# A change to a kernel

A Trainium2 kernel in raw Bass. Each change is traced through the code before it is run; then its result is given, and at the end why.

## The inputs

From the reference program:

~~~python
kernel_name = 'mk_macaron_d2_jaxref_r8_f7df9a'
~~~

The reference program's inputs, by name, type and shape:

~~~text
L0_attn_x: float32 [2, 1024, 256]
L0_attn_ln1_g: float32 [256]
L0_attn_ln1_b: float32 [256]
L0_attn_ln2_g: float32 [256]
L0_attn_ln2_b: float32 [256]
L0_attn_tm_decay: float32 [256]
L0_attn_tm_first: float32 [256]
L0_attn_tm_mk: float32 [1, 1, 256]
L0_attn_tm_mv: float32 [1, 1, 256]
L0_attn_tm_mr: float32 [1, 1, 256]
L0_attn_Wk: float32 [256, 256]
L0_attn_Wv: float32 [256, 256]
L0_attn_Wr: float32 [256, 256]
L0_attn_Wo: float32 [256, 256]
L0_attn_cm_mk: float32 [1, 1, 256]
L0_attn_cm_mr: float32 [1, 1, 256]
L0_attn_Wkey: float32 [1024, 256]
L0_attn_Wval: float32 [256, 1024]
L0_attn_Wcr: float32 [256, 256]
L0_ffn_gate_w: float32 [256, 8]
L0_ffn_w_gate: float32 [8, 256, 176]
L0_ffn_w_up: float32 [8, 256, 176]
L0_ffn_w_down: float32 [8, 176, 256]
L0_ffn_sw_gate: float32 [256, 352]
L0_ffn_sw_up: float32 [256, 352]
L0_ffn_sw_down: float32 [352, 256]
L1_attn_W_in: float32 [768, 256]
L1_attn_b_in: float32 [768]
L1_attn_W_out: float32 [256, 256]
L1_attn_b_out: float32 [256]
L1_ffn_gate_w: float32 [256, 32]
L1_ffn_wg: float32 [32, 256, 96]
L1_ffn_wu: float32 [32, 256, 96]
L1_ffn_wd: float32 [32, 96, 256]
L1_ffn_sg: float32 [256, 192]
L1_ffn_su: float32 [256, 192]
L1_ffn_sd: float32 [192, 256]
~~~

## The kernel

This version passes the check below. Parts that the changes do not touch are left out, as marked.

~~~python
import math
from contextlib import ExitStack
import concourse.bass as bass
from concourse import mybir
F32 = mybir.dt.float32
F32R = mybir.dt.float32r
I32 = mybir.dt.int32
ACT = mybir.ActivationFunctionType
ALU = mybir.AluOpType
AX = mybir.AxisListType
P = 128
D = 256
KD = D // P
BATCH, SEQ = 2, 1024
NTOK = BATCH * SEQ
BT = 512
NB = NTOK // BT
NT = BT // P
TT = NTOK // P
ST = SEQ // P
EPS = 1e-5
BIG = 16384.0
ROUND = 8388608.0
# ... lines 24 to 29 stand in the diff
        self.part = width // parts
        self.down_at = 2 * KD * width
        self.EW = self.down_at + parts * D
        self.TILES = (NTOK * top + experts * (P - 1)) // P
        self.PAIRS = -(-self.TILES // 2)
        self.ROWS = 2 * self.PAIRS * P
        self.NG = NT * top
        self.early = [min(self.PAIRS, (top * (t + 1) + experts) // 2) for t in range(TT)]
    def tiles_in(self, i):
        return min(2, self.TILES - 2 * i)
LY = [Layer(8, 2, 176, 2), Layer(32, 6, 96, 1)]
LAYER = [LY[0], LY[0], LY[1], LY[1]]
PAIR0 = [0, LY[0].PAIRS, 2 * LY[0].PAIRS, 2 * LY[0].PAIRS + LY[1].PAIRS]
GATHER0 = [0, NB * LY[0].NG, 2 * NB * LY[0].NG, 2 * NB * LY[0].NG + NB * LY[1].NG]
SH0, SH1 = 3, 2
CW0 = 3 * D
H1 = LY[1].H
EWS = 4 * H1 + D
HID = 8
SQW = KD * D
# ... lines 50 to 53 left out
WCOL = {"k1": 0, "k1p": 1, "k2": 2, "q1": 3, "q1p": 4, "q2": 5, "v1": 6, "v2": 7}
TAKEN = {"k1": 1, "k1p": 2, "q1": 3, "q1p": 4, "rn": 5, "v1": 6, "v2": 7}
class Chunk:
    def __init__(self, i, kind, f, b, c, n, bank, group, prods):
        self.i, self.kind, self.f, self.b, self.c, self.bank, self.group = i, kind, f, b, c, bank, group
        self.first, self.last = c == 0, c == n - 1
        self.prods = prods
        self.H = H1 if kind == "s1" else P
# ... lines 62 to 64 left out
        first = len(table)
# ... lines 66 to 81 left out
CH, RUN = chunk_table()
# ... lines 83 to 87 left out
def program(nc, x_in, w0s, w0e, wsq, wa0, w1, wsh1, win, wout, gate0, gate1, vecs, rope, bcol, brow, ident_in, tri_in, cvec_in, xd, yd, out):
    place = [32 * -(-nc.sbuf_base // 32)]
    def sb(name, shape, dt, at=None):
        size = 4
        for n in shape[1:]:
            size *= n
        if at is None:
            at = place[0]
            place[0] += 32 * -(-size // 32)
        return nc.alloc_sbuf_tensor_at(name, shape, dt, offset=at)
    def area(at):
        upto = [at]
        def inside(name, shape, dt):
            n = 4 * math.prod(shape[1:])
            at = upto[0]
            upto[0] += 32 * -(-n // 32)
            return sb(name, shape, dt, at)
        return inside, upto
    with ExitStack() as ctx:
        def sem(name):
            return ctx.enter_context(nc.semaphore(name))
# ... lines 109 to 139 left out
        st6 = sb("st6", [P, NT, 6], F32)
        rs = sb("rs", [P, 4, TT], F32)
# ... lines 142 to 151 stand in the diff
        r1_at = place[0]
        W0E = sb("W0E", [P, LY[0].E, LY[0].EW], F32)
        tb_at = place[0]
        xd_in = sb("xd_in", [P, X_RING, 2, D], F32)
# ... lines 156 to 161 stand in the diff
        G = sb("G", [P, G_RING, D], F32)
# ... lines 163 to 201 stand in the diff
        ring_at = upto[0]
        ring = inside("XHr", [P, 2, KD, BT], F32R)
        X2 = [sb(f"X2_{b}", [P, KD, BT], F32, (ring_at, tb_at)[b // 2] + b % 2 * KD * BT * 4) for b in range(NB)]
        assert upto[0] <= r1_at
        inside, upto = area(r1_at)
# ... lines 207 to 211 left out
        BCOL = inside("BCOL", [P, 8], F32)
# ... lines 213 to 222 left out
        XH[3, 1] = inside("XH3_1", [P, 2, KD, BT], F32R)
        assert upto[0] <= tb_end, (upto[0], tb_end)
        X32 = G[:, 0:4, :].rearrange("p (k a) d -> p k (a d)", k=KD)
        inside, upto = area(r1_at)
# ... lines 227 to 233 left out
        XH[3, 0] = ring
        XH[3, 2] = sb("XH3_2", [P, 2, KD, BT], F32R, qt_at - 2 * KD * BT * 4)
        XH[3, 3] = sb("XH3_3", [P, 2, KD, BT], F32R, qt_at)
        ps = ctx.enter_context(nc.psum_tensor("ps", [P, 8, BT], F32))
        YB, A_BANK, B_BANK = 0, 4, 6
        ROUTE, TURN2 = 4, 5
        TX, TGU, THT, TY = 0, 1, 3, 7
# ... lines 241 to 248 left out
        def down_bank(f, q):
            if f < 2:
                return TY
            return A_BANK + 1 if twofold(f, q) and q % 2 else 3
        S_of = {"s0": S0, "c": S0, "s1": S1}
        HL_of = {"s0": HL0, "c": HL0, "s1": HL1}
        def halves(ch):
            if ch.kind == "s0":
                at = lambda part, a, n: W0S[:, (2 * ch.c + part) * CW0 + a:(2 * ch.c + part) * CW0 + a + n]
# ... lines 258 to 260 left out
            if ch.kind == "s1":
                at = lambda part, a, n, h=P: WS1[0:h, (2 * ch.c + part) * EWS + a:(2 * ch.c + part) * EWS + a + n]
# ... lines 263 to 265 left out
            at = lambda part, a, n: WH[:, (2 * ch.c + part) * SQW + a:(2 * ch.c + part) * SQW + a + n]
# ... lines 267 to 270 left out
        def col(name, k):
            return vec[:, VCOL[name] + k:VCOL[name] + k + 1]
# ... lines 273 to 275 left out
        x_landed = [sem(f"x_landed{b}") for b in range(NB)]
# ... lines 277 to 294 stand in the diff
                self.zed = sem("rt_zed")
                self.score = sem("rt_score")
                self.mask = sem("rt_mask")
                self.ranked = sem("rt_ranked")
                self.slots = sem("rt_slots")
                self.ecol = sem("rt_ecol")
                self.erow = sem("rt_erow")
                self.emap = sem("rt_emap")
                self.wt = sem("rt_wt")
        class ChunkSems:
            def __init__(self):
                self.gu = sem("ck_gu")
                self.silu = sem("ck_silu")
                self.prod = sem("ck_prod")
                self.hi = sem("ck_hi")
                self.lo = sem("ck_lo")
                self.down = sem("ck_down")
                self.sum = sem("ck_sum")
        class TileSems:
# ... lines 314 to 324 stand in the diff
                self.sent = [sem(f"tl_sent{i}") for i in range(Y_RING)]
        class Mix0Sems:
            def __init__(self):
                self.aff1 = sem("a0_aff1")
                self.aff2 = sem("a0_aff2")
                self.dl1 = sem("a0_dl1")
                self.dl2 = sem("a0_dl2")
                self.mk = sem("a0_mk")
                self.mr = sem("a0_mr")
                self.mv = sem("a0_mv")
                self.pk = sem("a0_pk")
                self.pr = sem("a0_pr")
                self.pv = sem("a0_pv")
                self.po = sem("a0_po")
                self.kw = sem("a0_kw")
                self.sg = sem("a0_sg")
                self.narg = sem("a0_narg")
                self.ex = sem("a0_ex")
                self.wm = sem("a0_wm")
                self.xa = sem("a0_xa")
                self.ckm = sem("a0_ckm")
                self.crm = sem("a0_crm")
                self.psr = sem("a0_psr")
                self.sr = sem("a0_sr")
                self.xx = sem("a0_xx")
                self.edge = [sem("a0_edge1"), sem("a0_edge2")]
        class AttnSems:
            def __init__(self):
                self.made = sem("at_made")
                self.taken = sem("at_taken")
                self.krot = sem("at_krot")
                self.k2 = sem("at_k2")
                self.squares = sem("at_squares")
                self.std = sem("at_std")
                self.qrot = sem("at_qrot")
                self.q2 = sem("at_q2")
                self.wo = sem("at_wo")
                self.y = sem("at_y")
                self.add = sem("at_add")
                self.rn = sem("at_rn")
# ... lines 365 to 372 left out
        RT, CK, TL, A0, A1 = RouteSems(), ChunkSems(), TileSems(), Mix0Sems(), AttnSems()
        pieces = [(w0s[c], W0S, 2 * c * CW0, CW0) for c in range(SH0)] + [(wa0[h], WH, 2 * h * SQW, SQW) for h in range(HID)]
        SPLIT0, SPLIT1 = SH0, SH0 + HID
# ... lines 376 to 385 left out
        def _(sp):
# ... lines 387 to 389 left out
            for b in range(NB):
                sp.dma_start(XT[:, tiles_of(b), :], x_blocks[b]).then_inc(x_landed[b], 16)
                if b == 0:
                    sp.dma_start(rest[:, 0, 0:KD * 8], gate0).then_inc(raw_in, 16)
                    sp.dma_start(val[:, 0:2, :].rearrange("p a e -> p (a e)"), gate1).then_inc(raw_in, 16)
                    sp.dma_start(val[:, 2:6, :].rearrange("p a e -> p (a e)"), tri_in).then_inc(raw_in, 16)
            for i in range(SPLIT0):
                src, _, _, n = pieces[i]
                sp.dma_start(stage[:, i, 0:n], src).then_inc(raw_landed[i], 16)
# ... lines 399 to 410 stand in the diff
                behind = 6 if f < 2 else 7
                def send(q):
                    sp.wait_ge(TL.y, q + 1)
                    m = ly.tiles_in(q - q0)
                    sp.dma_start(pairs_of(yd[f // 2])[q - q0][:, 0:m], yo[:, q % Y_RING, 0:m]).then_inc(TL.sent[q % Y_RING], 16)
# ... lines 416 to 426 left out
                for q in range(q1 - behind, q1):
# ... lines 428 to 440 stand in the diff
            def next_weights(i):
# ... lines 442 to 455 stand in the diff
                    for dst, src in ((WIN, win), (COS, rope[0]), (SIN, rope[1]), (WOUT, wout), (BCOL, bcol), (BROW, brow)):
                        sp.dma_start(dst[:], src).then_inc(att_in, 16)
            sp.wait_ge(F_NORM[2].lo, NB)
            tiles(2, attention_weights)
            sp.wait_ge(CK.sum, GROUP["s", 3, 3] + 1)
# ... lines 461 to 466 left out
        def _(pool):
            def split(i, raw, dst, start, n):
                nc.gpsimd.tensor_scalar(dst[:, start:start + n], raw, 1.0, 0.0, ALU.mult, ALU.add).then_inc(hi_split, 1)
                pool.wait_ge(hi_split, i + 1)
                nc.gpsimd.tensor_tensor(dst[:, start + n:start + 2 * n], raw, dst[:, start:start + n].bitcast(F32),
                                        ALU.subtract).then_inc(w_ready, 1)
            def shared_weights(i):
                _, dst, start, n = pieces[i]
# ... lines 475 to 481 left out
            def inverse_lead(b):
                pool.wait_ge(T1_NORM.var, b + 1)
                power(lead[:, 2:4, :].rearrange("p a t -> p (a t)"), lead[:, 0:2, :].rearrange("p a t -> p (a t)"),
                      2 * NT).then_inc(T1_NORM.inv, 1)
            def scatter_tile(f, t):
# ... lines 487 to 493 stand in the diff
                for k in range(ly.K):
                    nc.gpsimd.indirect_dma_start(xd[f // 2][:, :], bass.IndirectOffsetOnAxis(ap=slot_of[:, t, k:k + 1], axis=0),
# ... lines 496 to 499 left out
            def gather(f, t):
                ly = LAYER[f]
                sent_upto(pool, PAIR0[f] + ly.early[t])
                for m in range(t * ly.K, (t + 1) * ly.K):
                    _, k, n = gather_of(f, m)
# ... lines 505 to 514 left out
            inverse(F_NORM[0], 3)
# ... lines 516 to 526 stand in the diff
                gather(0, t)
                if t == 4:
                    inverse_lead(0)
                if t == 7:
                    pool.wait_ge(A0.aff1, 1)
# ... lines 532 to 537 stand in the diff
                    inverse(T2_NORM, b2)
                if 0 <= b1 < NB:
                    pool.wait_ge(A0.aff1, b1 + 1)
# ... lines 541 to 546 stand in the diff
                    pool.wait_ge(A0.aff2, b2 + 1)
# ... lines 548 to 551 left out
                    difference(b2, 1, A0.dl2)
# ... lines 553 to 565 stand in the diff
                    inverse(F_NORM[2], t // NT)
# ... lines 567 to 585 left out
        def _(pe):
            mm = nc.tensor.matmul
# ... lines 588 to 593 left out
            def logits(f, b, bank):
# ... lines 595 to 602 left out
            def rank(f, b, bank):
                E = LAYER[f].E
# ... lines 605 to 610 left out
                upto = ps[:, bank, NT * E:(2 * NT - 1) * E].rearrange("p (t e) -> p t e", t=NT - 1)
# ... lines 612 to 614 left out
                mm(ps[:, bank, (2 * NT - 1) * E:2 * NT * E], ones, half(E), start=False, stop=True).then_inc(RT.ranked, 1)
            def expert_row(f, bank):
                pe.wait_ge(RT.ecol, f + 1)
# ... lines 618 to 625 stand in the diff
                    if ch.first:
                        pe.wait_ge(w_ready, SPLIT0 if ch.kind == "s0" else SPLIT2)
                    pe.wait_ge(F_NORM[ch.f].lo, ch.b + 1)
# ... lines 629 to 634 left out
                gate, up, _ = halves(ch)
# ... lines 636 to 642 left out
            def down(ch):
# ... lines 644 to 668 left out
            expert = {}
            def next_experts(f, q):
# ... lines 671 to 673 left out
                for r in range(4):
                    expert[2 * q + r] = pe.snap(regs[g][r], min_val=0, max_val=(LAYER[f].E - 1) * LAYER[f].EW)
# ... lines 676 to 686 stand in the diff
                                                       xd_in[:, q % X_RING, a, k * P:(k + 1) * P], ident[:, :])
                    last.then_inc(TL.turned, 1)
# ... lines 689 to 694 stand in the diff
                            last = nc.tensor.transpose(ps[0:ly.part, hth, n * P:(n + 1) * P],
                                                       hid[:, q % 2, a, c * ly.part:(c + 1) * ly.part], ident[:, :])
                    last.then_inc(TL.hturned, 1)
                def up(q):
# ... lines 699 to 705 stand in the diff
                        next_experts(f, q)
# ... lines 707 to 715 stand in the diff
                def down_rows(q):
# ... lines 717 to 722 stand in the diff
                                      flat[0:ly.part, bass.ds(expert[2 * q + a] + ly.down_at + c * D, D)],
                                      start=(c == 0), stop=(c == ly.parts - 1))
                    last.then_inc(TL.down, 1)
# ... lines 726 to 752 left out
            def first_prepare():
# ... lines 754 to 758 left out
                def first_logits(b):
# ... lines 760 to 762 left out
                    E = LY[0].E
# ... lines 764 to 804 left out
            def route_logits(b):
                pe.wait_ge(F_NORM[2].hi, b + 1)
                E = LY[1].E
# ... lines 808 to 863 left out
            def mixing():
# ... lines 865 to 871 left out
                for s in range(1, STAGES):
# ... lines 873 to 875 left out
                    for j in range(max(8, len(chunks))):
# ... lines 877 to 913 left out
                        if j == 7 and t2:
                            if nn and t1:
                                pe.wait_ge(RT.zed, NB + n + 1)
                            else:
# ... lines 918 to 923 stand in the diff
                    if d == SH0 + 1:
# ... lines 925 to 978 left out
            def logits_of(b):
                pe.wait_ge(F_NORM[3].hi, b + 1)
                E = LY[1].E
# ... lines 982 to 1053 left out
        def _(act):
# ... lines 1055 to 1058 left out
            def rows(norm, b, src):
                act.wait_ge(norm.scale, b + 1)
                for a in range(NT):
                    t = b * NT + a
                    fn(xnt[:, t, :], src[:, a, :], ACT.Identity, bias=rs[:, 2, t:t + 1], scale=rs[:, 1, t:t + 1]).then_inc(norm.rows, 1)
# ... lines 1064 to 1066 left out
            def score(f, b, bank):
                E = LAYER[f].E
# ... lines 1069 to 1079 left out
            def hidden(ch):
# ... lines 1081 to 1086 left out
                fn(HL_of[ch.kind][0:ch.H, 0, ch.i % 2, :], S_of[ch.kind][0:ch.H, ch.i % 2, :], ACT.Copy).then_inc(CK.hi, 1)
            def shared(f, b):
                chunks = RUN["s", f, b][0]
                for i, ch in enumerate(chunks):
                    silu(ch)
# ... lines 1092 to 1097 stand in the diff
                    rows(F_NORM[0], b, XT[:, tiles_of(b), :])
                def plain(b):
                    act.wait_ge(F_NORM[0].turned, b + 1)
                    fn(XP[b][:, :, :], ps[:, B_BANK:B_BANK + 2, :], ACT.Copy).then_inc(F_NORM[0].hi, 1)
# ... lines 1102 to 1124 left out
                for k in range(1, len(chunks)):
                    chunk(k)
                    if k == 1:
# ... lines 1128 to 1133 stand in the diff
            def route_plain(b):
                act.wait_ge(F_NORM[2].turned, b + 1)
                fn(X2[b][:, :, :], ps[:, TURN2:TURN2 + 2, :], ACT.Copy).then_inc(F_NORM[2].hi, 1)
            def route_split(b):
                act.wait_ge(F_NORM[2].hi, b + 1)
# ... lines 1139 to 1169 left out
            def tiles(f, beside=None, between=None):
                ly = LAYER[f]
                q0, q1 = PAIR0[f], PAIR0[f] + ly.PAIRS
                hth = THT if f < 2 else 2
                def turned(q):
                    act.wait_ge(TL.turned, q + 1)
# ... lines 1176 to 1188 stand in the diff
                        act.wait_ge(TL.hturned, q - 1)
                    m = ly.tiles_in(q - q0)
# ... lines 1191 to 1197 left out
                for q in range(q0, q1):
                    if q + 1 < q1:
                        turned(q + 1)
                    if f < 2:
                        if q > q0:
                            hturned(q - 1)
# ... lines 1204 to 1209 stand in the diff
                            hturned(q - 1)
# ... lines 1211 to 1216 stand in the diff
                    act.wait_ge(A0.xx, b - 1)
                for a in range(first, end):
                    t = b * NT + a
                    fn(XA[:, b % 2, a, :], XT[:, t, :], ACT.Identity, bias=lead[:, 4, a:a + 1], scale=lead[:, 2, a:a + 1])
                    fn(xnt[:, t, :], XT[:, t, :], ACT.Identity, bias=lead[:, 5, a:a + 1], scale=lead[:, 3, a:a + 1]).then_inc(T1_NORM.rows, 1)
            def affine(norm, b, which, gain, shift, bank, free, done):
# ... lines 1223 to 1230 left out
                for k in range(KD):
                    last = fn(Hb[which][:, k, 1:BT + 1], ps[:, bank + k, :], ACT.Identity, bias=col(shift, k), scale=col(gain, k))
                last.then_inc(done, 1)
            def first_values(b1):
# ... lines 1235 to 1249 stand in the diff
                if i == 15:
                    affine(T1_NORM, 0, 0, "ln1_g", "ln1_b", A_BANK, A0.mv, A0.aff1)
# ... lines 1252 to 1256 left out
            def mixing():
# ... lines 1258 to 1299 left out
                for d, ch in enumerate(DRAIN):
# ... lines 1301 to 1305 left out
                    if d == 2:
                        rows(F_NORM[1], NB - 1, XT[:, tiles_of(NB - 1), :])
                    if d == 3:
# ... lines 1309 to 1314 stand in the diff
                act.wait_ge(AT_NORM.turned, b + 1)
                if b >= 2:
                    A1.ready(act, b - 2, "v2")
                fn(XF[:, b % 2], ps[:, bank:bank + 2, :], ACT.Copy).then_inc(AT_NORM.hi, 1)
# ... lines 1319 to 1327 left out
            def keys(g):
                bank = lambda name: (len(SETS) * (g % 2) + SETS.index(name)) % 4
                col = lambda name: BCOL[:, WCOL[name]:WCOL[name] + 1]
# ... lines 1331 to 1355 left out
            def window():
# ... lines 1357 to 1385 left out
                for b in range(NB):
# ... lines 1387 to 1393 stand in the diff
            tiles(1, route_beside, route_between)
# ... lines 1395 to 1399 left out
        def _(dve):
            tt, ts, stt, copy = nc.vector.tensor_tensor, nc.vector.tensor_scalar, nc.vector.scalar_tensor_tensor, nc.vector.tensor_copy
            class Steps:
                def __init__(self):
                    self.n = 0
                def do(self, ins):
                    self.n += 1
                    ins.then_inc(dv, 1)
                def sync(self):
                    dve.wait_ge(dv, self.n)
# ... lines 1410 to 1448 left out
            def zed(f, b, bank):
                E = LAYER[f].E
# ... lines 1451 to 1495 left out
            def slots(f, b, bank):
                ly = LAYER[f]
                E = ly.E
# ... lines 1499 to 1574 left out
            def weight_pair(f, b, k):
                ly = LAYER[f]
                E, K = ly.E, ly.K
# ... lines 1578 to 1632 left out
            def tiles(f, per_pair, after, beside=None, ahead=None, between=None):
                ly = LAYER[f]
                q0, q1 = PAIR0[f], PAIR0[f] + ly.PAIRS
                lag = 1 if f < 2 else 2
                done = [0]
                def gated(q):
# ... lines 1639 to 1645 left out
                    tt(hid[:, q % 2, 0:m, 0:ly.H], hid[:, q % 2, 0:m, 0:ly.H], src, ALU.mult).then_inc(TL.hid, 1)
                def rows(q):
                    dve.wait_ge(TL.down, q + 1)
                    if q >= Y_RING:
# ... lines 1650 to 1662 stand in the diff
                    rounds = ly.K // 2
                    if f >= 2 and 2 <= q - q0 < 2 + NB * rounds:
                        n = q - q0 - 2
                        weight_pair(f, n // rounds, 2 * (n % rounds))
                    for _ in range(per_pair):
                        m = done[0]
                        if m < NB * ly.NG and q - q0 >= ly.early[m // ly.K] + after:
                            gathered(f, m)
# ... lines 1671 to 1678 stand in the diff
                def first_stats(b):
# ... lines 1680 to 1778 left out
            def keys_and_gates(b1):
# ... lines 1780 to 1785 left out
                mix(M[1], 0, "tm_mr").then_inc(A0.mr, 1)
            def values(b1):
                dve.wait_ge(A0.pk, b1 + 1)
# ... lines 1789 to 1804 stand in the diff
                stt(rows, ps[:, A_BANK:A_BANK + 2, :].rearrange("p a n -> p (a n)"), 0.5, rows, ALU.mult, ALU.add).then_inc(A0.xa, 1)
                dve.wait_ge(A0.xa, b1 + 1)
            def lead_in(i):
                if i == 11:
                    dve.wait_ge(g_used, GATHER0[0] + LY[0].NG)
                    lead_stats(0)
# ... lines 1811 to 1817 stand in the diff
                    lead_stats(1)
# ... lines 1819 to 1830 left out
            def mixing():
                stream, summed = [], []
                def finished(lag):
                    while len(summed) > lag:
                        ch = summed.pop(0)
                        if ch.last:
                            finish(ch)
# ... lines 1838 to 2071 left out
def expert_table(gate, up, down, ly):
    import numpy as np
    E, H = ly.E, ly.H
    gu = np.concatenate([gate, up], axis=2).reshape(E, KD, P, 2 * H).transpose(0, 2, 1, 3).reshape(E, P, KD * 2 * H)
# ... lines 2076 to 2092 left out
    w1 = np.ascontiguousarray(routed.reshape(E1 // 4, 4, P, EW1).transpose(0, 2, 1, 3).reshape(E1 // 4, P, 4 * EW1))
# ... lines 2094 to 2096 left out
    wsq = np.ascontiguousarray(np.concatenate([by_k(g(n).T) for n in ("Wk", "Wv", "Wr", "Wo", "Wcr")], axis=1))
    wa0 = np.ascontiguousarray(np.stack([np.concatenate([by_k(g("Wkey").T[:, cut(j)]), g("Wval").T[cut(j)]], axis=1) for j in range(HID)]))
    pair = np.arange(P) ^ 1
    first, second = np.arange(P), P + np.arange(P)
# ... lines 2101 to 2105 left out
    flat = lambda v: v.reshape(-1, P).T
# ... lines 2107 to 2123 left out
    xd = [nc.dram_tensor(f"xd{i}", (LY[i].ROWS, D), F32).ap() for i in range(2)]
    yd = [nc.dram_tensor(f"yd{i}", (LY[i].ROWS, D), F32).ap() for i in range(2)]
    program(nc, xd=xd, yd=yd, out=out, **aps)
    r = run_bass_kernel_spmd(nc, [arrays], core_ids=[0])
    return r.results[0]["out"].reshape(BATCH, SEQ, D)
~~~

## The check

Each version is built for the chip and then run in the instruction-level simulator with its race detector on. The run must end, and the outputs must be finite and agree with the reference within bounds. A version can fail by a data race, a semaphore race, a deadlock, NaN or inf, wrong values, a read of memory that it has not written, or a refusal by the build. The simulator fills memory that was never written with NaN and refuses most reads of bytes that still belong to an earlier tile.

## Change 1, to the kernel above

~~~diff
--- before.py
+++ after.py
@@ -24,6 +24,7 @@
 FAR = 4194304.0
 X_RING, Y_RING, G_RING = 4, 3, 8
 LAG = 2
+HALVED = (0, 1)
 class Layer:
     def __init__(self, experts, top, width, parts):
         self.E, self.K, self.H, self.parts = experts, top, width, parts
@@ -142,10 +143,13 @@
         lead = sb("lead", [P, 6, NT], F32)
         apart = sb("apart", [P, KD, 2], F32)
         XT = sb("XT", [P, TT, D], F32)
+        xnt_at = place[0]
         xnt = sb("xnt", [P, TT, D], F32)
         w_at = place[0]
         W0S = sb("W0S", [P, SH0 * 2 * CW0], F32R)
+        wsq_at = place[0]
         WSQ = sb("WSQ", [P, 5 * SQW], F32)
+        wh_at = place[0]
         WH = sb("WH", [P, HID * 2 * SQW], F32R)
         r2_at = place[0]
         place[0] += 38912
@@ -156,6 +160,7 @@
         xT = sb("xT", [P, 2, 2, KD, P], F32)
         s_at = place[0]
         hid = sb("hid", [P, 2, 2, LY[0].H], F32)
+        ht_at = place[0]
         hT = sb("hT", [P, 2, 4, P], F32)
         yo = sb("yo", [P, Y_RING, 2, D], F32)
         tb_end = place[0]
@@ -163,39 +168,51 @@
         assert place[0] <= nc.sbuf_usable_end, (place[0], nc.sbuf_usable_end)
         stage = sb("stage", [P, 3, CW0], F32, tb_at)
         xt_at = tb_at + 4 * X_RING * 2 * D
-        raw_wa = [sb("raw_wa0", [P, SQW], F32, tb_at + 4 * 3 * CW0)]
-        assert tb_at + 4 * (3 * CW0 + SQW) <= s_at
-        inside, upto = area(r2_at + NB * 4 * KD * BT * 2)
-        raw_wa += [inside(f"raw_wa{i}", [P, SQW], F32) for i in range(1, 4)]
-        assert upto[0] <= r1_at
-        raw_wa += [G[:, 2 * i:2 * i + 2, :].rearrange("p a d -> p (a d)") for i in range(4)]
+        hi_end = wh_at + 4 * LY[0].E * LY[0].EW
+        W0H = sb("W0H", [P, LY[0].E, LY[0].EW], F32R, wh_at)
+        W0L = sb("W0L", [P, LY[0].E, LY[0].EW], F32R, r1_at)
         inside, upto = area(s_at)
         S0 = inside("S0", [P, 2, BT], F32)
         HL0 = inside("HL0", [P, 2, 2, BT], F32R)
         assert upto[0] <= tb_end
         SR = sb("SR", [P, 2, NT, D], F32, tb_at)
         inside, upto = area(r2_at)
-        XA = inside("XA", [P, 2, NT, D], F32)
-        kw_at = upto[0]
         KW = inside("KW", [P, KD, BT], F32)
         Tm = inside("Tm", [P, KD, BT], F32)
+        xa_at = upto[0]
+        assert hi_end <= xa_at
+        XA = inside("XA", [P, 2, NT, D], F32)
+        sg_at = upto[0]
         SG = inside("SG", [P, KD, BT], F32)
         Hb = [inside("Hb0", [P, KD, BT + 1], F32)]
+        dl_at = upto[0]
         Dl = inside("Dl", [P, KD, BT], F32)
         M = [inside(f"M{i}", [P, KD, BT], F32) for i in range(2)] + [sb("M2", [P, KD, BT], F32, xt_at)]
         assert upto[0] <= r1_at, (upto[0], r1_at)
+        inside, upto = area(xnt_at + 2 * NT * D * 4)
+        KW0 = inside("KW0", [P, KD, BT], F32)
+        Tm0 = inside("Tm0", [P, KD, BT], F32)
+        assert upto[0] <= w_at
         XH, XP = {}, {}
         for b in range(NB):
             XH[0, b] = sb(f"XH0_{b}", [P, 2, KD, BT], F32R, r2_at + b * 8192)
             XP[b] = sb(f"XP{b}", [P, KD, BT], F32, r2_at + b * 8192 + 4096)
         inside, upto = area(r1_at)
         OPC = [inside(f"OPC{i}", [P, 2, KD, BT], F32R) for i in range(2)]
-        XH[1, 0] = inside("XH1_0", [P, 2, KD, BT], F32R)
-        XH[1, 1] = inside("XH1_1", [P, 2, KD, BT], F32R)
+        raw_wa = [inside(f"raw_wa{i}", [P, SQW], F32) for i in range(HID)]
         Hb.append(inside("Hb1", [P, KD, BT + 1], F32))
         assert upto[0] <= tb_at
-        XH[1, 2] = sb("XH1_2", [P, 2, KD, BT], F32R, kw_at)
-        XH[1, 3] = sb("XH1_3", [P, 2, KD, BT], F32R, r2_at)
+        XH[1, 0] = sb("XH1_0", [P, 2, KD, BT], F32R, tb_end)
+        XH[1, 1] = sb("XH1_1", [P, 2, KD, BT], F32R, sg_at)
+        XH[1, 2] = sb("XH1_2", [P, 2, KD, BT], F32R, xa_at)
+        XH[1, 3] = sb("XH1_3", [P, 2, KD, BT], F32R, dl_at)
+        halves_at = wh_at - 2 * 4 * 4 * KD * P
+        assert halves_at >= wsq_at and halves_at >= w_at + 2 * 4 * 4 * LY[1].EW
+        xTh = sb("xTh", [P, 2, 2, KD, P], F32R, xt_at)
+        hTh = sb("hTh", [P, 2, 4, P], F32R, ht_at)
+        xTl = [sb("xTl0", [P, 2, 2, KD, P], F32R, xa_at + 4 * NT * D), sb("xTl1", [P, 2, 2, KD, P], F32R, halves_at)]
+        hTl = [[sb("hTl0_0", [P, 4, P], F32R, hi_end), sb("hTl0_1", [P, 4, P], F32R, wh_at - 4 * SQW)],
+               [sb(f"hTl1_{i}", [P, 4, P], F32R, halves_at + 4096 + 2048 * i) for i in range(2)]]
         inside, upto = area(w_at)
         WE = inside("WE", [P, LY[1].E * LY[1].EW], F32)
         WS1 = inside("WS1", [P, SH1 * 2 * EWS], F32R)
@@ -277,18 +294,22 @@
         raw_landed = [sem(f"raw_landed{i}") for i in range(SH0)]
         wa_in, x_split = sem("wa_in"), sem("x_split")
         hi_split, w_ready = sem("hi_split"), sem("w_ready")
+        ew_hi, ew_lo = sem("ew_hi"), sem("ew_lo")
         w0e_in, wsq_in, w1_in, sh1_in, att_in = sem("w0e_in"), sem("wsq_in"), sem("w1_in"), sem("sh1_in"), sem("att_in")
-        filled = [sem("filled0"), sem("filled1")]
+        filled = sem("filled")
         scattered = [sem(f"scattered{f}") for f in range(4)]
         g_landed = [sem(f"g_landed{i}") for i in range(G_RING)]
         g_used, out_sent, dv = sem("g_used"), sem("out_sent"), sem("dv")
         class NormSems:
-            def __init__(self, name):
+            def __init__(self, name, parts=("hi", "lo")):
                 self.var, self.inv, self.scale = sem(name + "_var"), sem(name + "_inv"), sem(name + "_scale")
                 self.rows, self.turned = sem(name + "_rows"), sem(name + "_turned")
-                self.hi, self.lo = sem(name + "_hi"), sem(name + "_lo")
+                if "hi" in parts:
+                    self.hi = sem(name + "_hi")
+                if "lo" in parts:
+                    self.lo = sem(name + "_lo")
         F_NORM = [NormSems(f"nf{f}") for f in range(4)]
-        T1_NORM, T2_NORM, AT_NORM = NormSems("nt1"), NormSems("nt2"), NormSems("nat")
+        T1_NORM, T2_NORM, AT_NORM = NormSems("nt1", ()), NormSems("nt2"), NormSems("nat", ("hi",))
         class RouteSems:
             def __init__(self):
                 self.logits = sem("rt_logits")
@@ -314,11 +335,13 @@
             def __init__(self):
                 self.turned = sem("tl_turned")
                 self.xT = sem("tl_xT")
+                self.xlo = sem("tl_xlo")
                 self.gu = sem("tl_gu")
                 self.silu = sem("tl_silu")
                 self.hid = sem("tl_hid")
                 self.hturned = sem("tl_hturned")
                 self.hT = sem("tl_hT")
+                self.hlo = sem("tl_hlo")
                 self.down = sem("tl_down")
                 self.y = sem("tl_y")
                 self.landed = [sem(f"tl_landed{i}") for i in range(X_RING)]
@@ -399,12 +422,10 @@
             rows, left = NTOK, LY[0].ROWS
             while left:
                 n = min(rows, left)
-                sp.dma_start(xd[0][LY[0].ROWS - left:LY[0].ROWS - left + n], x_in[0:n]).then_inc(filled[0], 16)
+                sp.dma_start(xd[0][LY[0].ROWS - left:LY[0].ROWS - left + n], x_in[0:n]).then_inc(filled, 16)
                 left -= n
             sp.dma_start(W0E[:], w0e).then_inc(w0e_in, 16)
-            for i in range(SPLIT0, SPLIT1):
-                sp.dma_start(raw_wa[i - SPLIT0][:, :], pieces[i][0]).then_inc(wa_in, 16)
-            sp.dma_start(WSQ[:], wsq).then_inc(wsq_in, 16)
+            sp.dma_start(WSQ[:, 0:4 * SQW], wsq[:, 0:4 * SQW]).then_inc(wsq_in, 16)
             def tiles(f, between=None):
                 ly = LAYER[f]
                 q0, q1 = PAIR0[f], PAIR0[f] + ly.PAIRS
@@ -428,13 +449,14 @@
                     send(q)
             sp.wait_ge(w_ready, SPLIT0)
             tiles(0)
+            sp.wait_ge(TL.down, PAIR0[1])
+            for i in range(SPLIT0, SPLIT1):
+                sp.dma_start(raw_wa[i - SPLIT0][:, :], pieces[i][0]).then_inc(wa_in, 16)
+            sp.dma_start(WSQ[:, 4 * SQW:5 * SQW], wsq[:, 4 * SQW:5 * SQW]).then_inc(wsq_in, 16)
             sp.wait_ge(g_used, GATHER0[1])
             for r in range(LY[1].ROWS // NTOK):
-                sp.dma_start(xd[1][r * NTOK:(r + 1) * NTOK], x_in).then_inc(filled[1], 16)
+                sp.dma_start(xd[1][r * NTOK:(r + 1) * NTOK], x_in).then_inc(filled, 16)
             sp.wait_ge(CK.gu, RUN["c", 3][0][-1].i + 1)
-            sp.wait_ge(CK.gu, RUN["s", 1, 1][0][-1].i + 1)
-            sp.wait_ge(F_NORM[1].lo, 2)
-            sp.wait_ge(RT.logits, 4 + 2)
             sp.wait_ge(A0.crm, NB)
             sp.dma_start(W0E[:], w0e).then_inc(w0e_in, 16)
             sp.wait_ge(CK.sum, GROUP["c", 3] + 1)
@@ -442,14 +464,17 @@
                 if i == 1:
                     sp.wait_ge(CK.sum, GROUP["s", 1, 3] + 1)
                     sp.wait_ge(RT.logits, 4 + 4)
-                if i % 2 == 1 and i < 17:
-                    g = i // 2
-                    n = 4 * LY[1].EW
-                    sp.dma_start(WE[:, g * n:(g + 1) * n], w1[g]).then_inc(w1_in, 16)
+                if i in (1, 3, 5):
+                    expert_group((0, 1, 7)[i // 2])
+            def expert_group(g):
+                n = 4 * LY[1].EW
+                sp.dma_start(WE[:, g * n:(g + 1) * n], w1[g]).then_inc(w1_in, 16)
             tiles(1, next_weights)
             sp.wait_ge(TL.y, PAIR0[2])
             for c in range(SH1):
                 sp.dma_start(stage1[:, c, :], wsh1[c]).then_inc(sh1_in, 16)
+            for g in range(2, 7):
+                expert_group(g)
             def attention_weights(i):
                 if i == 3:
                     sp.wait_ge(CK.sum, GROUP["s", 2, 3] + 1)
@@ -487,7 +512,7 @@
                 ly = LAYER[f]
                 b = t // NT
                 if t == 0 and f % 2 == 0:
-                    pool.wait_ge(filled[f // 2], 16 * (-(-ly.ROWS // NTOK)))
+                    pool.wait_ge(filled, 16 * sum(-(-LY[l].ROWS // NTOK) for l in range(f // 2 + 1)))
                 if t % NT == 0:
                     pool.wait_ge(RT.slots, NB * f + b + 1)
                     pool.wait_ge(F_NORM[f].rows, NT * (b + 1))
@@ -516,11 +541,15 @@
             shared_weights(2)
             for b in range(NB):
                 scatter(0, b)
-            pool.wait_ge(wa_in, 16 * HID)
-            for i in range(SPLIT0, SPLIT1):
-                _, dst, start, n = pieces[i]
-                split(i, raw_wa[i - SPLIT0][:, :], dst, start, n)
-            pool.wait_ge(w_ready, SPLIT1)
+            def expert_low(l, e):
+                pool.wait_ge(ew_hi, LY[0].E * l + e + 1)
+                nc.gpsimd.tensor_tensor(W0L[:, e, :], W0E[:, e, :], W0H[:, e, :].bitcast(F32), ALU.subtract).then_inc(ew_lo, 1)
+            for e in range(LY[0].E):
+                expert_low(0, e)
+            def channel_weights(h):
+                pool.wait_ge(wa_in, 16 * HID)
+                _, dst, start, n = pieces[SPLIT0 + h]
+                split(SPLIT0 + h, raw_wa[h][:, :], dst, start, n)
             def difference(b, which, done):
                 nc.gpsimd.tensor_tensor(Dl[:, :, :], Hb[which][:, :, 1:BT + 1], Hb[which][:, :, 0:BT], ALU.subtract).then_inc(done, 1)
             for t in range(TT):
@@ -532,6 +561,8 @@
                     difference(0, 0, A0.dl1)
                 if t == 9:
                     inverse_lead(1)
+            for h in range(3):
+                channel_weights(h)
             for s in range(1, STAGES):
                 b1, b2, n, r = s, s - 1, s - 3, s - 4
                 if 0 <= b2 < NB:
@@ -541,6 +572,9 @@
                     if b1 >= 2:
                         pool.wait_ge(A0.crm, b1 - 1)
                     difference(b1, 0, A0.dl1)
+                if s == 1:
+                    channel_weights(3)
+                    channel_weights(4)
                 if 0 <= n < NB:
                     inverse(F_NORM[1], n)
                 if 0 <= b2 < NB:
@@ -553,13 +587,20 @@
                     pool.wait_ge(T2_NORM.rows, NT * (b2 + 1))
                     pool.wait_ge(A0.xa, b2 + 1)
                     nc.gpsimd.tensor_tensor(XT[:, tiles_of(b2), :], XT[:, tiles_of(b2), :], XA[:, b2 % 2], ALU.add).then_inc(A0.xx, 1)
+                if s == 1:
+                    for h in range(5, HID):
+                        channel_weights(h)
                 if b1 + 1 < NB:
                     inverse_lead(b1 + 1)
                 if 0 <= r < NB:
                     scatter(1, r)
             inverse(F_NORM[1], NB - 1)
+            for e in range(6):
+                expert_low(1, e)
             for b in range(STAGES - 4, NB):
                 scatter(1, b)
+            for e in range(6, LY[0].E):
+                expert_low(1, e)
             for t in range(10):
                 gather(1, t)
                 if t in (3, 7):
@@ -618,8 +659,8 @@
                 mm(ps[0:1, bank, 0:P], ecol[:, 13:14], ident[:, :], start=True, stop=True).then_inc(RT.erow, 1)
             def gate_up(ch, ahead):
                 if ch.kind == "c":
-                    if ch.first:
-                        pe.wait_ge(w_ready, SPLIT1)
+                    if ch.b == 0:
+                        pe.wait_ge(w_ready, SPLIT0 + ch.c + 1)
                     pe.wait_ge(T2_NORM.lo, ch.b + 1)
                     x = OPC[ch.b % 2]
                 else:
@@ -676,11 +717,15 @@
             def tiles(f, beside=None, ahead=None, between=None):
                 ly = LAYER[f]
                 q0, q1 = PAIR0[f], PAIR0[f] + ly.PAIRS
-                flat = W0E[:, :, :].rearrange("p e n -> p (e n)") if f < 2 else WE[:, :]
+                flat = WE[:, :]
+                whole = lambda w: w[:, :, :].rearrange("p e n -> p (e n)")
+                flat_hi, flat_lo = whole(W0H), whole(W0L)
                 hth = THT if f < 2 else 2
                 def turned(q):
                     pe.wait_ge(TL.landed[q % X_RING], 16 * (q // X_RING + 1))
                     pe.wait_ge(TL.xT, q)
+                    if f in HALVED:
+                        pe.wait_ge(TL.xlo, q)
                     for a in range(ly.tiles_in(q - q0)):
                         for k in range(KD):
                             last = nc.tensor.transpose(ps[:, TX, (2 * a + k) * P:(2 * a + k + 1) * P],
@@ -689,6 +734,8 @@
                 def hturned(q):
                     pe.wait_ge(TL.hid, q + 1)
                     pe.wait_ge(TL.hT, q)
+                    if f in HALVED:
+                        pe.wait_ge(TL.hlo, q)
                     for a in range(ly.tiles_in(q - q0)):
                         for c in range(ly.parts):
                             n = a * ly.parts + c
@@ -699,7 +746,7 @@
                     i = q - q0
                     if i == 0:
                         if f < 2:
-                            pe.wait_ge(w0e_in, 16 * (f + 1))
+                            pe.wait_ge(ew_lo, ly.E * (f + 1))
                         else:
                             pe.wait_ge(w1_in, 16 * 8)
                     if i % 2 == 0:
@@ -707,9 +754,20 @@
                     pe.wait_ge(TL.xT, q + 1)
                     pe.wait_ge(TL.hid, freed(f, q))
                     bank = up_bank(f, q)
+                    if f in HALVED:
+                        pe.wait_ge(TL.xlo, q + 1)
+                        for a in range(ly.tiles_in(i)):
+                            for k in range(KD):
+                                at = bass.ds(expert[2 * q + a] + k * 2 * ly.H, 2 * ly.H)
+                                dst = ps[:, bank + a, 0:2 * ly.H]
+                                mm(dst, xTh[:, q % 2, a, k, :], flat_hi[:, at], start=(k == 0), stop=False)
+                                mm(dst, xTh[:, q % 2, a, k, :], flat_lo[:, at], start=False, stop=False)
+                                last = mm(dst, xTl[f][:, q % 2, a, k, :], flat_hi[:, at], start=False, stop=(k == KD - 1))
+                        last.then_inc(TL.gu, 1)
+                        return
                     for a in range(ly.tiles_in(i)):
                         for k in range(KD):
-                            dst = ps[:, bank + a, 0:2 * ly.H] if f < 2 else ps[:, bank, a * 2 * ly.H:(a + 1) * 2 * ly.H]
+                            dst = ps[:, bank, a * 2 * ly.H:(a + 1) * 2 * ly.H]
                             last = mm(dst, xT[:, q % 2, a, k, :], flat[:, bass.ds(expert[2 * q + a] + k * 2 * ly.H, 2 * ly.H)],
                                       start=(k == 0), stop=(k == KD - 1))
                     last.then_inc(TL.gu, 1)
@@ -717,6 +775,17 @@
                     pe.wait_ge(TL.hT, q + 1)
                     pe.wait_ge(TL.y, freed(f, q))
                     ty = down_bank(f, q)
+                    if f in HALVED:
+                        pe.wait_ge(TL.hlo, q + 1)
+                        for a in range(ly.tiles_in(q - q0)):
+                            for c in range(ly.parts):
+                                at = bass.ds(expert[2 * q + a] + ly.down_at + c * D, D)
+                                dst, n = ps[:, ty, a * D:(a + 1) * D], a * ly.parts + c
+                                mm(dst, hTh[0:ly.part, q % 2, n, :], flat_hi[0:ly.part, at], start=(c == 0), stop=False)
+                                mm(dst, hTh[0:ly.part, q % 2, n, :], flat_lo[0:ly.part, at], start=False, stop=False)
+                                last = mm(dst, hTl[f][q % 2][0:ly.part, n, :], flat_hi[0:ly.part, at], start=False, stop=(c == ly.parts - 1))
+                        last.then_inc(TL.down, 1)
+                        return
                     for a in range(ly.tiles_in(q - q0)):
                         for c in range(ly.parts):
                             last = mm(ps[:, ty, a * D:(a + 1) * D], hT[0:ly.part, q % 2, a * ly.parts + c, :],
@@ -918,6 +987,7 @@
                                 pe.wait_ge(A0.aff2, b2 + 1)
                             if rr:
                                 pe.wait_ge(RT.slots, NB + r + 1)
+                            pe.wait_ge(wsq_in, 32)
                             to_rows(b2, WCR, M[2], A0.psr, A0.crm, B_BANK)
                         lagging(LAG)
                 for d, ch in enumerate(DRAIN):
@@ -1092,6 +1162,14 @@
                     if i:
                         hidden(chunks[i - 1])
                 hidden(chunks[-1])
+            def expert_high(l, e):
+                if e == 0:
+                    act.wait_ge(w0e_in, 16 * (l + 1))
+                    if l == 1:
+                        act.wait_ge(CK.down, RUN["c", NB - 1][0][-1].i + 1)
+                if l == 0 and e == 6:
+                    act.wait_ge(CK.gu, RUN["s", 0, 0][0][-1].i + 1)
+                fn(W0H[:, e, :], W0E[:, e, :], ACT.Copy).then_inc(ew_hi, 1)
             def first_prepare():
                 chunks = [ch for b in range(NB) for ch in RUN["s", 0, b][0]]
                 def normed(b):
@@ -1128,6 +1206,8 @@
                         split_high(2)
                     if k == 4:
                         split_high(3)
+                    if 3 <= k < 3 + LY[0].E:
+                        expert_high(0, k - 3)
                 hidden(chunks[-1])
             def routed_rows(b):
                 rows(F_NORM[2], b, XT[:, tiles_of(b), :])
@@ -1176,13 +1256,21 @@
                     if q >= 2:
                         act.wait_ge(TL.gu, q - 1)
                     m = ly.tiles_in(q - q0)
-                    fn(xT[:, q % 2, 0:m].rearrange("p a k t -> p (a k t)"), ps[:, TX, 0:m * D], ACT.Copy).then_inc(TL.xT, 1)
+                    rows_at = xTh if f in HALVED else xT
+                    fn(rows_at[:, q % 2, 0:m].rearrange("p a k t -> p (a k t)"), ps[:, TX, 0:m * D], ACT.Copy).then_inc(TL.xT, 1)
                 def hturned(q):
                     act.wait_ge(TL.hturned, q + 1)
                     if q >= 2:
                         act.wait_ge(TL.down, q - 1)
                     n_h = ly.tiles_in(q - q0) * ly.parts * P
-                    fn(hT[0:ly.part, q % 2].rearrange("p a t -> p (a t)")[:, 0:n_h], ps[0:ly.part, hth, 0:n_h], ACT.Copy).then_inc(TL.hT, 1)
+                    rows_at = hTh if f in HALVED else hT
+                    fn(rows_at[0:ly.part, q % 2].rearrange("p a t -> p (a t)")[:, 0:n_h], ps[0:ly.part, hth, 0:n_h], ACT.Copy).then_inc(TL.hT, 1)
+                def finished(q):
+                    act.wait_ge(TL.down, q + 1)
+                    if q >= Y_RING:
+                        act.wait_ge(TL.sent[q % Y_RING], 16 * (q // Y_RING))
+                    m = ly.tiles_in(q - q0)
+                    fn(yo[:, q % Y_RING, 0:m].rearrange("p a d -> p (a d)"), ps[:, down_bank(f, q), 0:m * D], ACT.Copy).then_inc(TL.y, 1)
                 def gate(q):
                     act.wait_ge(TL.gu, q + 1)
                     if q >= 2:
@@ -1204,6 +1292,8 @@
                         if between:
                             between(q - q0)
                         gate(q)
+                        if q > q0:
+                            finished(q - 1)
                     else:
                         gate(q)
                         if q > q0:
@@ -1211,6 +1301,8 @@
                     if beside:
                         beside(q - q0)
                 hturned(q1 - 1)
+                if f in HALVED:
+                    finished(q1 - 1)
             def lead_rows(b, first=0, end=NT):
                 act.wait_ge(T1_NORM.scale, b + 1)
                 if b >= 2:
@@ -1235,15 +1327,17 @@
                 act.wait_ge(A0.pk, b1 + 1)
                 if b1:
                     act.wait_ge(A0.wm, b1)
+                kw = KW if b1 else KW0
                 for k in range(KD):
-                    last = fn(KW[:, k, :], ps[:, A_BANK + k, :], ACT.Identity, bias=col("tm_first", k))
+                    last = fn(kw[:, k, :], ps[:, A_BANK + k, :], ACT.Identity, bias=col("tm_first", k))
                 last.then_inc(A0.kw, 1)
             def powers(b1):
                 act.wait_ge(A0.pr, b1 + 1)
                 fn(SG[:, :, :], ps[:, A_BANK:A_BANK + 2, :], ACT.Tanh, scale=0.5).then_inc(A0.sg, 1)
                 act.wait_ge(A0.narg, b1 + 1)
-                fn(KW[:, :, :], Tm[:, :, :], ACT.Exp, scale=-1.0)
-                fn(Tm[:, :, :], Tm[:, :, :], ACT.Exp).then_inc(A0.ex, 1)
+                kw, tm = (KW, Tm) if b1 else (KW0, Tm0)
+                fn(kw[:, :, :], tm[:, :, :], ACT.Exp, scale=-1.0)
+                fn(tm[:, :, :], tm[:, :, :], ACT.Exp).then_inc(A0.ex, 1)
             def lead_in(i):
                 if i in (13, 14):
                     lead_rows(0, 2 * (i - 13), 2 * (i - 12))
@@ -1309,6 +1403,8 @@
                         high(1, NB - 1, A_BANK)
                     if d == 5:
                         score(1, NB - 1, A_BANK)
+                    if 3 <= d < 3 + LY[0].E:
+                        expert_high(1, d - 3)
                 for ch in stream:
                     hidden(ch)
             def flipped(b, bank):
@@ -1387,7 +1483,6 @@
                     shared(3, b)
             act.wait_ge(consts_ready, 1)
             first_prepare()
-            act.wait_ge(w_ready, SPLIT0 + 1)
             tiles(0, lead_in)
             lead_out()
             mixing()
@@ -1650,13 +1745,34 @@
                         dve.wait_ge(TL.sent[q % Y_RING], 16 * (q // Y_RING))
                     m = ly.tiles_in(q - q0)
                     copy(yo[:, q % Y_RING, 0:m].rearrange("p a d -> p (a d)"), ps[:, down_bank(f, q), 0:m * D]).then_inc(TL.y, 1)
+                def x_low(q):
+                    dve.wait_ge(TL.xT, q + 1)
+                    if q >= 2:
+                        dve.wait_ge(TL.gu, q - 1)
+                    m = ly.tiles_in(q - q0)
+                    flat = lambda v: v[:, q % 2, 0:m].rearrange("p a k t -> p (a k t)")
+                    tt(flat(xTl[f]), ps[:, TX, 0:m * D], flat(xTh).bitcast(F32), ALU.subtract).then_inc(TL.xlo, 1)
+                def h_low(q):
+                    dve.wait_ge(TL.hT, q + 1)
+                    if q >= 2:
+                        dve.wait_ge(TL.down, q - 1)
+                    n = ly.tiles_in(q - q0) * ly.parts
+                    flat = lambda v: v[0:ly.part, 0:n, :].rearrange("p a t -> p (a t)")
+                    tt(flat(hTl[f][q % 2]), ps[0:ly.part, THT, 0:n * P], flat(hTh[:, q % 2]).bitcast(F32), ALU.subtract).then_inc(TL.hlo, 1)
+                if f in HALVED:
+                    x_low(q0)
                 for q in range(q0, q1):
+                    if f in HALVED:
+                        if q + 1 < q1:
+                            x_low(q + 1)
+                        if q > q0:
+                            h_low(q - 1)
                     if ahead:
                         ahead(q - q0)
                     gated(q)
                     if between:
                         between(q - q0)
-                    if q >= q0 + lag:
+                    if f not in HALVED and q >= q0 + lag:
                         rows(q - lag)
                     if f < 2 and q - q0 < NB:
                         weights(f, q - q0)
@@ -1671,8 +1787,11 @@
                             done[0] += 1
                     if beside:
                         beside(q - q0)
-                for q in range(q1 - lag, q1):
-                    rows(q)
+                if f in HALVED:
+                    h_low(q1 - 1)
+                else:
+                    for q in range(q1 - lag, q1):
+                        rows(q)
                 return done[0]
             def first_prepare():
                 chunks = [ch for b in range(NB) for ch in RUN["s", 0, b][0]]
@@ -1789,16 +1908,18 @@
                 mix(M[0], 0, "tm_mv").then_inc(A0.mv, 1)
             def exponents(b1):
                 dve.wait_ge(A0.kw, b1 + 1)
-                stt(Tm[:, :, :], KW[:, :, :], -1e38, KW[:, :, :], ALU.max, ALU.subtract).then_inc(A0.narg, 1)
+                kw, tm = (KW, Tm) if b1 else (KW0, Tm0)
+                stt(tm[:, :, :], kw[:, :, :], -1e38, kw[:, :, :], ALU.max, ALU.subtract).then_inc(A0.narg, 1)
             def weighed(b1):
                 dve.wait_ge(A0.pv, b1 + 1)
                 dve.wait_ge(A0.ex, b1 + 1)
-                st.do(tt(KW[:, :, :], KW[:, :, :], ps[:, A_BANK:A_BANK + 2, :], ALU.mult))
-                st.sync()
-                st.do(tt(KW[:, :, :], KW[:, :, :], Tm[:, :, :], ALU.mult))
+                kw, tm = (KW, Tm) if b1 else (KW0, Tm0)
+                st.do(tt(kw[:, :, :], kw[:, :, :], ps[:, A_BANK:A_BANK + 2, :], ALU.mult))
+                st.sync()
+                st.do(tt(kw[:, :, :], kw[:, :, :], tm[:, :, :], ALU.mult))
                 st.sync()
                 dve.wait_ge(A0.pr, b1 + 1)
-                stt(M[1][:, :, :], SG[:, :, :], 1.0, KW[:, :, :], ALU.add, ALU.mult).then_inc(A0.wm, 1)
+                stt(M[1][:, :, :], SG[:, :, :], 1.0, kw[:, :, :], ALU.add, ALU.mult).then_inc(A0.wm, 1)
             def attended(b1):
                 rows = XA[:, b1 % 2].rearrange("p a d -> p (a d)")
                 dve.wait_ge(A0.po, b1 + 1)
@@ -1811,7 +1932,6 @@
                 if i == 12:
                     lead_offsets(0)
                 if i == 16:
-                    dve.wait_ge(w_ready, SPLIT1)
                     keys_and_gates(0)
                 if i == 17:
                     dve.wait_ge(g_used, GATHER0[0] + 2 * LY[0].NG)
~~~

### Trace

1. Hunks in order.
- HALVED=(0,1) added.
- Layout: W0H (F32R) at wh_at and W0L over W0E. KW/Tm now precede XA, and KW0/Tm0 sit in xnt blocks 2 and 3. raw_wa is now in r1. XH1_0..3 move to G, sg_at, xa_at and dl_at. xTh/hTh lie on xT/hT; xTl/hTl are added.
- Semaphores: ew_hi, ew_lo, xlo, hlo added; filled merged; hi/lo dropped for some norms.
- SP: wa0 and the fifth WSQ part load after tiles(0); three waits removed before the second W0E; WE groups reordered.
- Pool: expert_low and channel_weights spread out.
- PE: three-pass matmuls, new waits.
- ACT: expert_high, xTh/hTh, finished writes yo.
- DVE: x_low, h_low; no rows for f<2; the w_ready wait removed.

2. Byte map, relative to w_at. LY[0]: E=8, EW=704+512=1216, TILES=39, PAIRS=20. LY[1]: EW=640, TILES=127. W0S takes 18432, WSQ runs to 28672, WH to 61440 (r2), r1 is 100352. W0H is 8·4864=38912, so it ends at r2+6144 (hi_end). KW is r2+0, Tm r2+4096, XA r2+8192, SG r2+16384, Hb0 r2+20480, Dl r2+24608, M0 r2+28704, M1 up to r2+36896, below 38912. r1: OPC 16384, raw_wa 16384, Hb1 4128, total 36896 of 38912. KW0+Tm0 end exactly at w_at. halves_at = 20480, which equals two WE groups (2·10240), so both asserts hold. The net SBUF footprint does not grow.

3. W0H over XH0_0: experts 6 and 7 reach r2+6144, inside XH0_0/XP0. Experts 0..5 end at 29184 < 32768, inside WH, which nothing else uses yet. `if l == 0 and e == 6: act.wait_ge(CK.gu, RUN["s", 0, 0]...)` holds the others until PE has read XH0_0. k runs to 11 over 12 chunks, so `3 <= k < 3 + 8` emits all eight. W0L is an elementwise subtraction over W0E at the same addresses, after ew_hi; PE waits `ew_lo, ly.E * (f + 1)`. Ordered.

4. Scratch during tiles(0). hTl0_0 is r2+6144..8192, the end of Tm; hTl0_1 is Wcr's place in WSQ; xTl0 is r2+12288..16384, XA[:,1]. Block 0 uses KW0/Tm0, so Tm is untouched. lead_rows(0) writes XA[:,0] only, ending at r2+12288. Where lead_rows(1) is called is left out; `lead_out()` follows `finished(q1 - 1)`, which waits TL.down 20, so a call there would be ordered. Does KW0 hit a scatter still reading xnt? It is written late in tiles(0), after pairs came back from xd, so scatters are past.

5. Wcr and wa0 reloads. SP waits `TL.down, PAIR0[1]`=20, so PE has left W0H, W0L and hTl0. Pool waits `wa_in, 128` before writing WH. Could a wait on wsq_in ≥ 16 mix two DMAs? The second is issued only after down(19), while PE needs Wk for block 0 inside tiles(0); that wait line is left out. WCR waits 32. For filled: 3 fills give 48; the other 8 come after g_used shows f=0 gathered, so 48 and 176 are unambiguous.

6. Channel weights. PE asks `w_ready, SPLIT0 + ch.c + 1` for block 0; Pool splits 0..2 before stage 1, 3..4 within it and 5..7 after xx(0). xx(0) needs T2 rows and xa for block 0, neither of which comes from a "c" chunk. No cycle. The hi_split indexes 3..10 remain consecutive.

7. XH1 homes. XH1_0 on G: written at n=0 (stage 3), after f=0 gathers; gather(1,0) waits for five f=1 pairs sent, and PE issues those after the shared chunks. XH1_1 on SG/Hb0 at stage 4: the last b1 is 3, stage 3. XH1_2 on XA at stage 5: Pool's last read is xx(3) in stage 4, and inverse(F_NORM[1],2) follows it on Pool. The Trainium skill's GPSIMD page says Pool instructions are no barrier between cores, yet each core finishes its own share in order, and inverse's completion joins all eight. That gives ACT the order. XH1_3 on Dl/M0 comes in the drain, after their use.

8. Second W0E load. Removed waits protected XH1_0/1, formerly in r1; r1 now holds OPC, raw_wa and Hb1, covered by CK.gu of c3 and A0.crm. expert_high(1,0) waits w0e_in 32 and CK.down of c3, so WH is free; KW/Tm are finished as well. Must d reach 10? DRAIN's definition is left out. Distinct homes for all four XH1 blocks suggest twelve shared chunks there, which would suffice; a list of fewer than eleven would leave ew_lo short and hang.

9. Pipeline for pairs q=20, 21, middle 30, last 39. ACT iteration q: turned(q+1), hturned(q-1), gate(q), finished(q-1). DVE: x_low(q+1), h_low(q-1), gated(q). h_low(29) needs hT 30, which ACT made just before gate(30); finished(29) needs down 30, which needs hlo 30. At q=39 there is no x_low; the tail does hturned(39), h_low(39), finished(39). No cycle. Last pair m=1: slices use tiles_in.

10. PSUM. The Trainium skill says two engines on one bank and quadrant collide, reads included. DVE reads TX after `TL.xT, q + 1`, hence after ACT; PE's next transpose waits xT and xlo. THT follows the same pattern with hT and hlo. TY is read by ACT only, and down waits TL.y. Each group starts once and its six or so matmuls run consecutively, so the first_mm rule of the PSUM page is met. Slots xTl/hTl are reused after TL.gu and TL.down of q-2.

11. TL.y passes from ACT to DVE at f=2: ACT's finished(39) precedes its turned(40) by program order, and that leads to down(40), which DVE awaits. Single order.

12. WE groups: 3 in tiles(1) and 5 later give 128. Groups 0, 1 end at 20480, just below xTl1. Group 7 is r2+10240..20480 over XH1_1/2; the i==1 wait on sum and logits covers it. Groups 2..6 come after TL.y 40, hence after W0H's last use. X2_0 over XH1_3 is written after a PE turn in tiles(1).

13. Operands: F32R halves come from ACT Copy or subtraction writes; DVE has one PSUM input per op. hi·hi+hi·lo+lo·hi loses only lo·lo, near fp32.

14. Forecast: a pass. The riskiest access is W0H's rewrite over WH, closed by `act.wait_ge(CK.down, RUN["c", NB - 1][0][-1].i + 1)`. The residual risk lies in the unseen DRAIN length, the lead_rows(1) position and the first wsq_in wait.

Verdict before the run: it passes the check (chance of passing: 75 in 100).

### Result

The version passed the check.

## Why change 1 passed

A near version failed with a data race:

~~~text
RaceCondition: Single-core race (core 0)
WRITE(M1_111) without proper synchronization with prior op READ(hTl0_1_143) which is PE instruction #916, but this WRITE is only synchronized with PE instructions through #913.
Prior Instruction I-5334 :  PE Matmult out=[dt.float32@ps_set+3584:[[4096, 128], [1, 256]]] in=[dt.float32r@W0H_99_set:R[PE_tmp_5328][[9728, 88], [1, 256]], dt.float32r@hTl0_1_143_set:[[512, 88], [1, 128]]] start_tensor_calc=False stop_tensor_calc=False tile_size=(128, 128) tile_position=(0, 0) 
[cut]
~~~

From that version to this one:

~~~diff
--- before.py
+++ after.py
@@ -212,5 +212,5 @@
         hTh = sb("hTh", [P, 2, 4, P], F32R, ht_at)
         xTl = [sb("xTl0", [P, 2, 2, KD, P], F32R, xa_at + 4 * NT * D), sb("xTl1", [P, 2, 2, KD, P], F32R, halves_at)]
-        hTl = [[sb("hTl0_0", [P, 4, P], F32R, hi_end), sb("hTl0_1", [P, 4, P], F32R, r1_at - 4 * 4 * P)],
+        hTl = [[sb("hTl0_0", [P, 4, P], F32R, hi_end), sb("hTl0_1", [P, 4, P], F32R, wh_at - 4 * SQW)],
                [sb(f"hTl1_{i}", [P, 4, P], F32R, halves_at + 4096 + 2048 * i) for i in range(2)]]
         inside, upto = area(w_at)
@@ -426,5 +426,5 @@
                 left -= n
             sp.dma_start(W0E[:], w0e).then_inc(w0e_in, 16)
-            sp.dma_start(WSQ[:], wsq).then_inc(wsq_in, 16)
+            sp.dma_start(WSQ[:, 0:4 * SQW], wsq[:, 0:4 * SQW]).then_inc(wsq_in, 16)
             def tiles(f, between=None):
                 ly = LAYER[f]
@@ -453,4 +453,5 @@
             for i in range(SPLIT0, SPLIT1):
                 sp.dma_start(raw_wa[i - SPLIT0][:, :], pieces[i][0]).then_inc(wa_in, 16)
+            sp.dma_start(WSQ[:, 4 * SQW:5 * SQW], wsq[:, 4 * SQW:5 * SQW]).then_inc(wsq_in, 16)
             sp.wait_ge(g_used, GATHER0[1])
             for r in range(LY[1].ROWS // NTOK):
@@ -987,4 +988,5 @@
                             if rr:
                                 pe.wait_ge(RT.slots, NB + r + 1)
+                            pe.wait_ge(wsq_in, 32)
                             to_rows(b2, WCR, M[2], A0.psr, A0.crm, B_BANK)
                         lagging(LAG)
~~~

The easiest place to break is `hTl0_1`, the 2048-byte low half of odd pairs' hidden rows. PE reads it throughout `tiles(0)`, while DVE already writes block 0's mixing buffers at `if i == 16: keys_and_gates(0)`, which ends in `mix(M[1], 0, "tm_mr")`.

The near version placed it at `r1_at - 4 * 4 * P`, which is r2+36864. `M1` ends at r2+36896, so 32 bytes overlap; only 2016 bytes were free there. The message names that pair: a write of `M1_111` ordered only through PE #913, against the read of `hTl0_1_143` by #916. Likely that read belongs to pair 15: `h_low(15)` waits only for `TL.down` 14.

This version uses `wh_at - 4 * SQW`, exactly Wcr's 2048 bytes of `WSQ`. Three lines make that loan safe. The first load is cut to `WSQ[:, 0:4 * SQW]`. The Wcr load follows `sp.wait_ge(TL.down, PAIR0[1])`, when all 20 pairs have been read. `pe.wait_ge(wsq_in, 32)` precedes the `to_rows` that uses `WCR`.

The deciding rule comes from the message: accesses to shared bytes by two engines, at least one of them a write, need an ordering wait, however few bytes they share.

On a chip. No chip run of this version is shown, and a pass in the simulator leaves that open.

The trace in hindsight. Step 5 decided it: Wcr is loaded only after `TL.down` 20, and `WCR` waits for 32. Step 4 placed `hTl0_1` in Wcr's slot, and step 2's `M1` end at r2+36896 is the number that sinks the near version. Step 14 named `W0H` over `WH` as riskiest; the near run shows the hidden-row scratch was the tighter spot.

The pass settles, for the simulator, the doubts about DRAIN's length, `lead_rows(1)` and the first `wsq_in` wait. Steps 4, 5, 7, 8 and 12 rested partly on left-out lines: the `lead_rows(1)` call, the Wk wait, the tile order against shared chunks, DRAIN, and the PE turn that precedes the write of `X2`.

To carry over. When scratch is laid over buffers of a later phase, add up each buffer's end in bytes with padding, and check whether that phase's first writes begin while the scratch is still read. Where it borrows a weight's slot, check that the load is held until the last read and that the weight's reader waits for that later load.
